# Filler matmuls on the tensor engine at start-up, before the first scores and before the expert phase, with one new semaphore raised from the scatter code

A Trainium2 kernel in raw Bass, reviewed for correctness before it was run.

## The reference

~~~python
import numpy as np
import jax
import jax.numpy as jnp
def _softmax(x, axis=-1):
    return jax.nn.softmax(x, axis=axis)
def _gelu(x):
    return jax.nn.gelu(x, approximate=True)
def _silu(x):
    return jax.nn.silu(x)
def _sigmoid(x):
    return jax.nn.sigmoid(x)
def _layernorm(x, axis=-1, eps=1e-05):
    m = jnp.mean(x, axis=axis, keepdims=True)
    v = jnp.var(x, axis=axis, keepdims=True)
    return (x - m) / jnp.sqrt(v + eps)
def _scatter_add(tgt, idx, src, axis=0):
    return tgt.at[idx].add(src)
def _segment_sum(src, seg, n):
    return jax.ops.segment_sum(src, seg, n)
kernel_name = 'mk_adaln_d1_jaxref_r8_9ca452'
def setup_inputs(seed: int=0):
    np.random.seed(seed)
    _w = jnp.asarray
    def _L0_attn_setup():
        import jax, jax.numpy as jnp
        import numpy as np
        B, T, C, H = (2, 256, 128, 16)
        D_K = C // H
        key = jax.random.key(seed)
        kx, kq, kk, kv, ko = jax.random.split(key, 5)
        std_qkv = (2.0 / (C + H * D_K)) ** 0.5
        std_o = (2.0 / (H * D_K + C)) ** 0.5
        return {'x': jax.random.normal(kx, (B, T, C), dtype=jnp.float32), 'Q': jax.random.normal(kq, (C, H, D_K), dtype=jnp.float32) * std_qkv, 'K': jax.random.normal(kk, (C, H, D_K), dtype=jnp.float32) * std_qkv, 'V': jax.random.normal(kv, (C, H, D_K), dtype=jnp.float32) * std_qkv, 'O': jax.random.normal(ko, (H * D_K, C), dtype=jnp.float32) * std_o}
    _L0_attn_in = _L0_attn_setup()
    def _L0_ffn_setup():
        import jax, jax.numpy as jnp
        import numpy as np
        E = 8
        K = 2
        CAP_FACTOR = 1.0
        key = jax.random.key(seed)
        ks = jax.random.split(key, 5)
        B, T, C, H = (4, 256, 128, 512)
        x = jax.random.normal(ks[0], (B, T, C), dtype=jnp.float32)
        Wr = jax.random.normal(ks[1], (C, E), dtype=jnp.float32) * 0.02
        br = jnp.zeros((E,), jnp.float32)
        W1 = jax.random.normal(ks[2], (E, C, H), dtype=jnp.float32) * 0.02
        b1 = jnp.zeros((E, H), jnp.float32)
        W2 = jax.random.normal(ks[3], (E, H, C), dtype=jnp.float32) * 0.02
        b2 = jnp.zeros((E, C), jnp.float32)
        return {'x': x, 'Wr': Wr, 'br': br, 'W1': W1, 'b1': b1, 'W2': W2, 'b2': b2}
    _L0_ffn_in = _L0_ffn_setup()
    _L0_c = _w((lambda *s: np.random.randn(*s).astype(np.float32) * 0.05)(8, 128))
    _L0_wmod = _w((lambda *s: np.random.randn(*s).astype(np.float32) * 0.05)(128, 6 * 128) * 128 ** (-0.5))
    _d = {'L0_attn_x': _L0_attn_in['x'], 'L0_attn_Q': _L0_attn_in['Q'], 'L0_attn_K': _L0_attn_in['K'], 'L0_attn_V': _L0_attn_in['V'], 'L0_attn_O': _L0_attn_in['O'], 'L0_ffn_Wr': _L0_ffn_in['Wr'], 'L0_ffn_br': _L0_ffn_in['br'], 'L0_ffn_W1': _L0_ffn_in['W1'], 'L0_ffn_b1': _L0_ffn_in['b1'], 'L0_ffn_W2': _L0_ffn_in['W2'], 'L0_ffn_b2': _L0_ffn_in['b2'], 'L0_c': _L0_c, 'L0_wmod': _L0_wmod}
    _x0 = _d['L0_attn_x']
    _d['L0_attn_x'] = jax.random.normal(jax.random.fold_in(jax.random.key(seed), 1), (8, 512, 128), dtype=_x0.dtype)
    del _x0
    return _d
def reference(L0_attn_x, L0_attn_Q, L0_attn_K, L0_attn_V, L0_attn_O, L0_ffn_Wr, L0_ffn_br, L0_ffn_W1, L0_ffn_b1, L0_ffn_W2, L0_ffn_b2, L0_c, L0_wmod):
    def _L0_attn_ref(x, Q, K, V, O):
        import jax, jax.numpy as jnp
        import numpy as np
        B, T, C, H = (2, 256, 128, 16)
        D_K = C // H
        d_k = Q.shape[-1]
        q = jnp.einsum('btc,chd->bhtd', x, Q)
        k = jnp.einsum('btc,chd->bhtd', x, K)
        v = jnp.einsum('btc,chd->bhtd', x, V)
        w = jnp.einsum('bhtd,bhzd->bhtz', q, k) * d_k ** 0.5
        t = w.shape[-1]
        mask = jnp.tril(jnp.ones((t, t), dtype=bool))
        w = jnp.where(mask, w, -jnp.inf)
        w = jax.nn.softmax(w, axis=-1)
        o = jnp.einsum('bhtz,bhzd->bhtd', w, v)
        b, h, tt, dk = o.shape
        o = jnp.transpose(o, (0, 2, 1, 3)).reshape(b, tt, h * dk)
        return jnp.einsum('bti,ic->btc', o, O)
    def _L0_ffn_ref(x, Wr, br, W1, b1, W2, b2):
        import jax, jax.numpy as jnp
        import numpy as np
        E = 8
        K = 2
        CAP_FACTOR = 1.0
        B, T, C = x.shape
        N = B * T
        xf = x.reshape(N, C)
        logits = xf @ Wr + br
        topv, topi = jax.lax.top_k(logits, K)
        gates = jax.nn.softmax(topv, axis=-1)
        rw = jnp.zeros((N, E), xf.dtype).at[jnp.arange(N)[:, None], topi].set(gates)
        cap = int(N * K / E * CAP_FACTOR)
        sel = jax.nn.one_hot(topi, E, dtype=jnp.int32).sum(1)
        rank = jnp.cumsum(sel, axis=0) - sel
        keep = (sel > 0) & (rank < cap)
        tok = jnp.broadcast_to(jnp.arange(N, dtype=jnp.int32)[:, None], (N, E))
        eid = jnp.broadcast_to(jnp.arange(E, dtype=jnp.int32)[None, :], (N, E))
        rank_c = jnp.where(keep, rank, cap)
        buf = jnp.full((E, cap), N, dtype=jnp.int32)
        buf = buf.at[eid, rank_c].set(tok, mode='drop')
        xpad = jnp.concatenate([xf, jnp.zeros((1, C), xf.dtype)], axis=0)
        xg = xpad[buf]
        h = jax.nn.gelu(jnp.einsum('ecd,edh->ech', xg, W1) + b1[:, None, :], approximate=False)
        out = jnp.einsum('ech,ehd->ecd', h, W2) + b2[:, None, :]
        rw_pad = jnp.concatenate([rw, jnp.zeros((1, E), rw.dtype)], axis=0)
        w = rw_pad[buf, jnp.arange(E, dtype=jnp.int32)[:, None]]
        weighted = out * w[..., None]
        final = jnp.zeros((N + 1, C), xf.dtype).at[buf.reshape(-1)].add(weighted.reshape(-1, C))
        return final[:N].reshape(B, T, C)
    x = L0_attn_x
    mod = (_silu(L0_c) @ L0_wmod).reshape(L0_c.shape[0], 6, 1, -1)
    sa, ca, ga, sb, cb, gb = (mod[:, 0], mod[:, 1], mod[:, 2], mod[:, 3], mod[:, 4], mod[:, 5])
    ga = (2 * (ga >= 0) - 1) * jnp.maximum(jnp.abs(ga), 0.25)
    gb = (2 * (gb >= 0) - 1) * jnp.maximum(jnp.abs(gb), 0.25)
    h = _layernorm(x, axis=-1) * (1 + ca) + sa
    x = x + ga * _L0_attn_ref(h, L0_attn_Q, L0_attn_K, L0_attn_V, L0_attn_O)
    h = _layernorm(x, axis=-1) * (1 + cb) + sb
    x = x + gb * _L0_ffn_ref(h, L0_ffn_Wr, L0_ffn_br, L0_ffn_W1, L0_ffn_b1, L0_ffn_W2, L0_ffn_b2)
    return x
_drawn_inputs = setup_inputs
def setup_inputs(seed=0):
    import zlib
    import numpy as np
    out = dict(_drawn_inputs(seed))
    spreads = {'L0_ffn_br': (0.0, 0.498), 'L0_ffn_b1': (0.0, 0.8), 'L0_ffn_b2': (0.0, 0.588)}
    factors = {'L0_ffn_Wr': 4.224, 'L0_ffn_W1': 7.452, 'L0_ffn_W2': 6.787}
    for name, (base, spread) in spreads.items():
        noise = np.random.default_rng([zlib.crc32(name.encode()), seed]).standard_normal(out[name].shape)
        drawn = base * np.exp(spread * noise) if base else spread * noise
        out[name] = jnp.asarray(drawn.astype(out[name].dtype))
    for name, factor in factors.items():
        out[name] = (out[name] * factor).astype(out[name].dtype)
    return out
~~~

## The kernel before

This version passed the check below.

Parts that the change does not touch are left out, as marked.

~~~python
from contextlib import ExitStack
import concourse.bass as bass
from concourse import mybir
F32 = mybir.dt.float32
BF16 = mybir.dt.bfloat16
U32 = mybir.dt.uint32
ALU = mybir.AluOpType
ACT = mybir.ActivationFunctionType
AX = mybir.AxisListType
P = 128
B, T, C, H = 8, 512, 128, 16
D = C // H
NT = T // P
N = B * T
E = 8
FF = 512
NF = FF // P
CAP = N * 2 // E
ROW = 2 * C + 2
MOD, H2, GATE, DEST = slice(0, C), slice(C, 2 * C), 2 * C, 2 * C + 1
FAR = 1.0e6
NEG = -3.0e38
EPS = 1e-5
SCALE = float(D) ** 0.5
HALVES = 2
HH = H // HALVES
ORDER = [0, 2, 4, 6, 1, 3, 5, 7]
PARTS = 3
QROWS = PARTS * D
SROWS = PARTS * QROWS
MROW = SROWS
LROWS = SROWS + PARTS
LOADS = 16 * 2 * PARTS
KPARTS = 2 * PARTS - 1
UNITS = ([(0, p, 1) for p in range(8)] + [(1, p, 1) for p in range(8)]
         + [(2, p, 2) for p in range(0, 8, 2)] + [(3, p, 4) for p in range(0, 8, 4)])
UH = len(UNITS)
UB = HALVES * UH
GROUPS = [range(0, 4), range(4, 8), range(8, 12), range(12, 16), range(16, 20), range(20, 22)]
GB = HALVES * len(GROUPS)
SRING = 3
TRING = 3
PRING = UH // 2
FILLS = 16
ZEROS = 8
FILL_AT = [UB + 4 + 7 * i for i in range(FILLS)] + [UB + 124 + 13 * i for i in range(ZEROS)]
# ... lines 47 to 56 left out
SCORE, SHIFT = UB, 88
OUT = SHIFT + UB
ROUTE = OUT + UB
LAST = ROUTE + 57
# ... lines 61 to 66 left out
PV_AT = [SHIFT + g for g in (8, 12, 15, 19, 23, 25, 29, 33, 37, 44, 47, 46)]
AT = {
# ... lines 69 to 79 left out
R_LOG = 42
R_TOP1, R_LOG2, R_TOP2, R_GAP = (42, 42, 43, 43, 44), 46, (47, 47, 48, 48, 49), 49
R_SEL, R_SWAP, R_IDS, R_DEN, R_ONE, R_TWO, R_RANK = 49, 52, 54, 53, 54, 57, 55
SCATTER_AT = [ROUTE + g for g in (20, 21, 33, 37, 38, 47, 48, 53)]
M_USES = {
# ... lines 85 to 96 left out
def adaln_moe_kernel(nc, x, wq, wk, wv, wo, wr, br, w1, b1, w2, b2, cT, wmod, out):
    ctx = ExitStack()
    with ctx:
        def sb(name, shape, dt=F32):
            return ctx.enter_context(nc.sbuf_tensor(name, shape, dt))
        def sem(name):
            return ctx.enter_context(nc.semaphore(name))
        modd = nc.dram_tensor("mod_dram", [B, 4 * C], F32).ap()
        qd = nc.dram_tensor("q_dram", [PARTS, P, T], BF16).ap()
        kd = nc.dram_tensor("k_dram", [KPARTS, P, T], BF16).ap()
        slots = nc.dram_tensor("slots_dram", [E * CAP, ROW], F32).ap()
        picks = nc.dram_tensor("picks_dram", [2 * N, C], F32).ap()
# ... lines 109 to 139 left out
        upper = sb("upper", [P, P], BF16)
        onesb = sb("onesb", [P, P], BF16)
        erev = sb("erev", [P, E])
        tokid = sb("tokid", [P, 2, NT])
        vhalf = sb("vhalf", [P, NT])
        empty = sb("empty", [P, ROW])
        zeros = sb("zeros", [P, T])
# ... lines 147 to 160 left out
        k32 = sb("k32", [P, T])
        qpart = sb("qpart", [P, PARTS, T], BF16)
        kpart = sb("kpart", [P, PARTS, T], BF16)
        vtmp = sb("vtmp", [P, NT, C])
        negmax = sb("negmax", [P, 2, 4, HH])
        negrest = sb("negrest", [P, 2, 4, HH])
        mparts = sb("mparts", [P, 2, 4, PARTS, HH], BF16)
        mT = sb("mT", [PARTS * HH, 2, T], BF16)
        oS = sb("oS", [P, 2, T])
        rsum = sb("rsum", [P, 2, 16, 2])
# ... lines 171 to 189 left out
        carry = sb("carry", [P, E])
        prod = sb("prod", [P, 2, NT, E])
        myrank = sb("myrank", [P, 2, NT])
        myslot = sb("myslot", [P, 2, NT])
        over = sb("over", [P, 2, NT])
        index = sb("index", [P, 2, 2, NT], U32)
        qf = qrows[:, :, :, :].rearrange("p a h t -> p (a h t)").bitcast(F32)
        kf = krows[:, :, :, :].rearrange("p a h t -> p (a h t)").bitcast(F32)
        hid = qf[:, 0:2 * NF * T].rearrange("p (a k t) -> p a k t", a=2, k=NF)
        slotT = qf[:, 4096:4096 + 2 * T].rearrange("p (a t) -> p a t", a=2)
        ysum = qf[:, 5120:5120 + T].rearrange("p (j c) -> p j c", j=NT)
        yout = qf[:, 5632:5632 + 2 * T].rearrange("p (a j c) -> p a j c", a=2, j=NT)
        two = kf.rearrange("p (b k j c) -> p b k j c", b=B, k=2, j=NT)
        slotin = prob[:, :, :].rearrange("p a t -> p (a t)")[:, 0:4 * NT * ROW]\
            .rearrange("p (a j c) -> p a j c", a=4, j=NT)
        dest = sb("dest", [P, 4, NT], U32)
        ps = ctx.enter_context(nc.psum_tensor("ps", [P, 8, T], F32))
        SB_, TB, OB, M = 0, SRING, SRING + TRING, SRING + TRING + 1
        mb = ps[:, M, :].bitcast(BF16)
        names = """masks_set maskrow0 x0_in x_in wqkv_in wo_in mod_w_in route_w_in b_in prefilled zeroed mod_stored modB_in
        c_exp c_set modT_mm modrow_mm mod_T mod_row mod_sgn mod_abs mod_max mod_out
        consts ident0 consts_b carry0 ones_set ones_in vclear vones
        s1_bn s1_var s1_v s1_rstd s1_off s1_norm s1_tr h1_ready
        q_mm k_mm v_mm v_copied q1 q2 q3 qr k1 k2 k3 kr v_placed
        q_stored k_stored half0_loaded half1_loaded
        scored maxed n1 nr n2 n3 m_tr m_copied mrow0_in mrow1_in
        shifted expd masked pved o_copied o_tr o_rec o_norm oT_tr oT_copied proj_mm wo_ga x1_done
        s2_bn s2_var s2_v s2_rstd s2_off s2_norm h2_a h2_b rows_b h2T_tr h2T_copied logit_mm
        r_log r_top1 r_eq1 r_pick1 r_best1 r_swap r_hot1 r_log2 r_top2 r_eq2 r_pick2 r_best2 r_hot2 r_sel
        g_gap g_exp g_den g_one g_two id_set rank_mm r_rank r_carry r_prod r_myrank r_myslot
        r_over r_index scattered0 scattered1 id_next table_in
        w_in0 w_in1 slot_in0 slot_in1 slot_in2 slot_in3 slot_tr slot_T hid_mm hid_done y_mm y_add y_done dest_done
        picked0 picked1 gb_in0 gb_in1 x2_low x2 out_done""".split()
        S = {n: sem(n) for n in names}
        two_in = [sem(f"two_in{b}") for b in range(B)]
        low_in = [sem(f"low_in{b}") for b in range(0, B, 4)]
        block = ctx.enter_context(nc.Block())
        def earlier(b, back=1):
            return b >= back
        def down_bank(n, j):
            return (5, 6, 7, 4)[j] if n == 2 * E - 1 else 4 + n % 2
        @block.sync
        def _(sp):
            sp.dma_start(xall[:, 0], x[0].rearrange("(j p) c -> p j c", p=P)).then_inc(S["x0_in"], 16)
            sp.dma_start(cT_sb[:, :], cT).then_inc(S["mod_w_in"], 16)
            sp.dma_start(wmod_sb, wmod).then_inc(S["mod_w_in"], 16)
            sp.dma_start(wq_sb[:, :], wq).then_inc(S["wqkv_in"], 16)
            sp.dma_start(wk_sb[:, :], wk).then_inc(S["wqkv_in"], 16)
            sp.dma_start(wv_sb[:, :], wv).then_inc(S["wqkv_in"], 16)
            sp.dma_start(xall[:, 1:B], x[1:B].rearrange("b (j p) c -> p b j c", p=P)).then_inc(S["x_in"], 16)
            sp.dma_start(wo_sb[:, :], wo).then_inc(S["wo_in"], 16)
            sp.dma_start(wr_sb[:, :], wr).then_inc(S["route_w_in"], 16)
            sp.dma_start(br_sb[:, :], br.partition_broadcast(P)).then_inc(S["route_w_in"], 16)
            sp.dma_start(b1_sb[:, :], b1).then_inc(S["b_in"], 16)
            sp.dma_start(b2_sb[:, :, :], b2.partition_broadcast(P)).then_inc(S["b_in"], 16)
            sp.wait_ge(S["ones_set"], 1)
            for z in range(2):
                sp.dma_start(krows[MROW:LROWS, z].rearrange("p h (n m) -> p (h n) m", m=P),
                             onesb[0:PARTS, None, :].to_broadcast([PARTS, H * NT, P])).then_inc(S["ones_in"], 16)
            def load_modulation():
                sp.wait_ge(S["mod_out"], 3)
# ... lines 251 to 253 left out
            def store_parts(b):
                if earlier(b):
                    sp.wait_ge(S["half0_loaded"], LOADS * b)
                    sp.wait_ge(S["half1_loaded"], LOADS * b)
                for a in range(PARTS):
                    sp.wait_ge(S[f"q{a + 1}"], b + 1)
                    sp.dma_start(qd[a], qpart[:, a]).then_inc(S["q_stored"], 16)
                for a in range(PARTS):
                    sp.wait_ge(S[f"k{a + 1}"], b + 1)
                    for i in range(a, KPARTS, PARTS):
                        sp.dma_start(kd[i], kpart[:, a]).then_inc(S["k_stored"], 16)
            def load_rows(b, half):
                par, heads = b % 2, slice(half * HH, (half + 1) * HH)
                done = S["half0_loaded" if half == 0 else "half1_loaded"]
                sp.wait_ge(S["q_stored"], 16 * PARTS * (b + 1))
                for j in range(PARTS):
                    sp.dma_start(qrows[j * QROWS:(j + 1) * QROWS, par, heads].rearrange("p h t -> p (h t)"),
                                 qd.rearrange("a (d h) t -> (a d) h t", d=D)[:, heads].rearrange("p h t -> p (h t)"))\
                      .then_inc(done, 16)
                sp.wait_ge(S["k_stored"], 16 * KPARTS * (b + 1))
                for j in range(PARTS):
                    sp.dma_start(krows[j * QROWS:(j + 1) * QROWS, par, heads].rearrange("p h t -> p (h t)"),
                                 kd[j:j + PARTS].rearrange("a (d h) t -> (a d) h t", d=D)[:, heads]
                                 .rearrange("p h t -> p (h t)")).then_inc(done, 16)
            def load_maxima(b, half):
                par, heads = b % 2, slice(half * HH, (half + 1) * HH)
                sp.wait_ge(S["m_copied"], 2 * b + half + 1)
                for i in range(PARTS):
                    sp.dma_start(qrows[MROW + i:MROW + i + 1, par, heads],
                                 mT[i * HH:(i + 1) * HH, half]).then_inc(S[f"mrow{half}_in"], 16)
            def load_gb(b):
# ... lines 285 to 288 left out
                sp.dma_start(rows[:, b % 2, :, :, MOD].rearrange("p k j c -> p (k j) c"),
                             modB[:, b, None, 3 * C:4 * C].to_broadcast([P, 2 * NT, C]))\
                  .then_inc(S[f"gb_in{b % 2}"], 16)
            def copy_row(b):
# ... lines 293 to 329 left out
                    sp.wait_ge(S["dest_done"], n - 3)
                sp.dma_start(slotin[:, n % 4], slots[n * T:(n + 1) * T, :].rearrange("(j p) c -> p j c", p=P))\
                  .then_inc(S[f"slot_in{n % 4}"], 16)
            def load_expert(e):
                if e >= 2:
                    sp.wait_ge(S["y_mm"], 2 * e - 2)
                sp.dma_start(w1_sb[:, e % 2], w1[e]).then_inc(S[f"w_in{e % 2}"], 16)
                sp.dma_start(w2_sb[:, e % 2], w2[e].rearrange("(k p) c -> p k c", p=P)).then_inc(S[f"w_in{e % 2}"], 16)
            sp.wait_ge(S["o_copied"], 2 * B)
            load_expert(0)
            load_expert(1)
            for par in range(2):
                sp.wait_ge(S[f"scattered{par}"], 16 * 2 * NT * (B // 2))
            for n in range(2 * E):
                load_slots(n)
                if n >= 4 and n % 2 == 0:
                    load_expert(n // 2)
            pv = picks.rearrange("(k b p j) c -> b k p j c", k=2, b=B, p=P)
            for k, e in ((0, E - 1), (1, E)):
                for par in range(2):
                    sp.wait_ge(S[f"picked{par}"], 16 * NT * e)
                for b in range(B):
                    sp.dma_start(two[:, b, k], pv[b, k]).then_inc(two_in[b] if k else low_in[b // 4], 16)
            for b in range(B):
                sp.wait_ge(S["x2"], b + 1)
                sp.dma_start(out[b].rearrange("(j p) c -> p j c", p=P), xall[:, b]).then_inc(S["out_done"], 16)
            sp.wait_ge(S["out_done"], 16 * B)
        @block.tensor
        def _(pe):
            mm = nc.tensor.matmul
            pe.wait_ge(S["mod_w_in"], 32)
            pe.wait_ge(S["c_set"], 3)
            for j, z in enumerate((0, 1, 3, 4)):
                last = mm(ps[:, M, j * B:(j + 1) * B], wmod_sb[:, z * C:(z + 1) * C], csilu[:, :],
                          start=True, stop=True)
            last.then_inc(S["modT_mm"], 1)
            pe.wait_ge(S["mod_T"], 4)
            pe.wait_ge(S["consts"], 7)
            pe.wait_ge(S["wqkv_in"], 48)
            def modulation_rows():
                mm(ps[0:B, OB, :], csilu[:, :], wmod_sb[:, 2 * C:6 * C], start=True, stop=True)\
                    .then_inc(S["modrow_mm"], 1)
            def m_free(name, b):
                use = m_before(name, b)
                if use:
                    pe.wait_ge(S[use[0]], use[1])
            def h1_T(b):
                pe.wait_ge(S["s1_norm"], NT * (b + 1))
                m_free("h1_T", b)
                for j in range(NT):
                    last = nc.tensor.transpose(ps[:, M, j * P:(j + 1) * P], l1[:, j, :], ident[:, :])
                last.then_inc(S["s1_tr"], 1)
            def queries(b):
                pe.wait_ge(S["h1_ready"], b + 1)
                m_free("q", b)
                mm(ps[:, M, :], wq_sb[:, :], h1T[:, :], start=True, stop=True).then_inc(S["q_mm"], 1)
            def keys(b):
                m_free("k", b)
                mm(ps[:, M, :], wk_sb[:, :], h1T[:, :], start=True, stop=True).then_inc(S["k_mm"], 1)
            def value_rows(b):
                m_free("v", b)
                for j in range(NT):
                    last = mm(ps[:, M, j * P:(j + 1) * P], h1T[:, j * P:(j + 1) * P], wv_sb[:, :],
                              start=True, stop=True)
                last.then_inc(S["v_mm"], 1)
            def maxima_T(b, half):
                pe.wait_ge(S["n3"], 2 * b + half + 1)
                m_free(f"m{half}", b)
                for j in range(NT):
                    last = nc.tensor.transpose(mb[0:PARTS * HH, j * P:(j + 1) * P],
                                               mparts[:, half, j].rearrange("p a h -> p (a h)"), identb[:, :])
                last.then_inc(S["m_tr"], 1)
            def score(b, s):
# ... lines 403 to 408 left out
                if not back or earlier(b):
                    pe.wait_ge(S["maxed"], UB * (b - back) + before + 1)
                bank = ps[:, SB_ + ring(s, SRING), :]
                for i in range(nh):
                    h = half * HH + pos + i
                    last = mm(bank[:, i * w:(i + 1) * w], qrows[0:SROWS, b % 2, h, qb * P:(qb + 1) * P],
                              krows[0:SROWS, b % 2, h, 0:w], start=(i == 0), stop=(nh == 1), skip_group_check=True)
                if nh == 1:
                    last.then_inc(S["scored"], 1)
                    return
                diag = bank[:, 0:nh * w].rearrange("p (n w) -> p n w", n=nh)[:, :, qb * P:w]
                mm(diag, identb[:, :], mask[:, 0:nh, :], start=False, stop=True,
                   skip_group_check=True).then_inc(S["scored"], 1)
            def shifted(b, s):
                half, (kind, pos, nh) = s // UH, UNITS[s % UH]
# ... lines 424 to 429 left out
                if not back or earlier(b):
                    pe.wait_ge(S["expd"], UB * (b - back) + before + 1)
                bank = ps[:, TB + ring(s, TRING), :]
                for i in range(nh):
                    h = half * HH + pos + i
                    last = mm(bank[:, i * w:(i + 1) * w], krows[0:LROWS, b % 2, h, kind * P:(kind + 1) * P],
                              qrows[0:LROWS, b % 2, h, kind * P:T], start=True, stop=True)
                last.then_inc(S["shifted"], 1)
            def values(b, half, g):
# ... lines 439 to 446 left out
                for v in GROUPS[g]:
                    kind, pos, nh = UNITS[v]
                    w = width(kind)
                    for i in range(nh):
                        grp, slt = (pos + i) % 4, (pos + i) // 4
                        head = half * HH + ORDER[pos + i]
                        last = mm(ps[32 * grp:32 * grp + 32, OB, kind * P:T], vpad[:, b % 2, kind, head, :],
                                  prob[:, (half * UH + v) % PRING, i * w:(i + 1) * w],
                                  start=(kind == 0 and slt == 0), stop=(kind == 3 and slt == 1),
                                  skip_group_check=True)
                last.then_inc(S["pved"], 1)
            def sums_T(b, half):
# ... lines 459 to 470 left out
            def project(b):
# ... lines 472 to 474 left out
                for j in range(NT):
                    last = mm(ps[:, M, j * P:(j + 1) * P], oT[:, j * P:(j + 1) * P], wo_ga[:, :],
                              start=True, stop=True)
                last.then_inc(S["proj_mm"], 1)
            def h2_T(b):
# ... lines 480 to 484 left out
            def logits(b):
# ... lines 486 to 489 left out
                for j in range(NT):
                    last = mm(ps[:, M, j * E:(j + 1) * E], h2T[:, j * P:(j + 1) * P], wr_sb[:, :],
                              start=True, stop=True)
                last.then_inc(S["logit_mm"], 1)
            def ranks(b):
                pe.wait_ge(S["r_sel"], b + 1)
                m_free("rank", b)
                for j in range(NT + 1):
                    reg = ps[:, M, j * E:(j + 1) * E]
                    for k in range(j):
                        last = mm(reg, onesb[:, :], sel[:, k, :], start=(k == 0), stop=(j == NT and k == j - 1))
                    if j < NT:
                        last = mm(reg, upper[:, :], sel[:, j, :], start=(j == 0), stop=True)
                last.then_inc(S["rank_mm"], 1)
            def m_due(n, name):
                return due(n, AT[name])
            def step(n):
                b = m_due(n, "m1")
                if b is not None:
                    maxima_T(b, 1)
                b = m_due(n, "o1_T")
                if b is not None:
                    sums_T(b, 1)
                b = m_due(n, "rank")
                if b is not None:
                    ranks(b)
                b = m_due(n, "o_T")
                if b is not None:
                    heads_T(b)
                b = m_due(n, "h1_T")
                if b is not None:
                    h1_T(b)
                b = m_due(n, "q")
                if b is not None:
                    queries(b)
                b = m_due(n, "k")
                if b is not None:
                    keys(b)
                b = m_due(n, "proj")
                if b is not None:
                    project(b)
                b = m_due(n, "v")
                if b is not None:
                    value_rows(b)
                    if b == 0:
                        modulation_rows()
                b = m_due(n, "o0_T")
                if b is not None:
                    sums_T(b, 0)
                b = m_due(n, "m0")
                if b is not None:
                    maxima_T(b, 0)
                b = m_due(n, "h2_T")
                if b is not None:
                    h2_T(b)
                b = m_due(n, "logit")
                if b is not None:
                    logits(b)
                b, s = unit(n, SCORE)
                if b is not None:
                    score(b, s)
                b, s = unit(n, SHIFT)
                if b is not None:
                    shifted(b, s)
                for z, g in enumerate(PV_AT):
                    b = due(n, g)
                    if b is not None:
                        values(b, z // len(GROUPS), z % len(GROUPS))
            for n in range(UB * (B - 1) + LAST):
                step(n)
            def up(n):
                if n % 2 == 0:
                    pe.wait_ge(S[f"w_in{n // 2 % 2}"], 32 * (n // 4 + 1))
                pe.wait_ge(S["slot_T"], n + 1)
                for k in range(NF):
                    if n:
                        pe.wait_ge(S["hid_done"], NF * (n - 1) + k + 1)
                    mm(ps[:, k, :], w1_sb[:, n // 2 % 2, k * P:(k + 1) * P], slotT[:, n % 2, :],
                       start=True, stop=True).then_inc(S["hid_mm"], 1)
            def slots_T(n):
                pe.wait_ge(S[f"slot_in{n % 4}"], 16 * (n // 4 + 1))
                if n:
                    pe.wait_ge(S["slot_T"], n)
                for j in range(NT):
                    last = nc.tensor.transpose(ps[:, 6, j * P:(j + 1) * P], slotin[:, n % 4, j, H2], ident[:, :])
                last.then_inc(S["slot_tr"], 1)
            def down(n):
                pe.wait_ge(S["hid_done"], NF * (n + 1))
                if n >= 2:
                    pe.wait_ge(S["y_add"], n - 1)
                for j in range(NT):
                    for k in range(NF):
                        last = mm(ps[:, down_bank(n, j), j * P:(j + 1) * P], hid[:, n % 2, k, j * P:(j + 1) * P],
                                  w2_sb[:, n // 2 % 2, k, :], start=(k == 0), stop=(k == NF - 1))
                    if n == 2 * E - 1 or j == NT - 1:
                        last.then_inc(S["y_mm"], 1)
            pe.wait_ge(S["r_carry"], B)
            pe.wait_ge(S["maxed"], UB * B)
            pe.wait_ge(S["expd"], UB * B)
            pe.wait_ge(S["o_copied"], 2 * B)
            slots_T(0)
            slots_T(1)
            up(0)
            for n in range(2 * E):
                if n + 1 < 2 * E - 1:
                    up(n + 1)
                if n + 2 < 2 * E:
                    slots_T(n + 2)
                if n == 2 * E - 1:
                    up(n)
                    pe.wait_ge(S["slot_T"], 2 * E)
                    pe.wait_ge(S["y_add"], 2 * E - 1)
                down(n)
        @block.scalar
        def _(act):
            fn = nc.scalar.activation
            act.wait_ge(S["mod_w_in"], 32)
            fn(csig[:, :], cT_sb[:, :], ACT.Exp, scale=-1.0).then_inc(S["c_exp"], 1)
            def h1_copy(b):
                if not earlier(b):
                    act.wait_ge(S["mod_T"], 4)
                act.wait_ge(S["s1_tr"], b + 1)
                fn(h1T[:, :], ps[:, M, :], ACT.Identity, bias=saT[:, b:b + 1],
                   scale=caT[:, b:b + 1]).then_inc(S["h1_ready"], 1)
            def normalised(b, z, l_, x_, off, rstd):
                act.wait_ge(S[f"s{z}_off"], b + 1)
                if earlier(b):
                    act.wait_ge(S["s1_tr" if z == 1 else "h2T_tr"], b)
                    if z == 2:
                        act.wait_ge(S["h2_a"], b)
                for j in range(NT):
                    fn(l_[:, j, :], x_[:, j, :], ACT.Identity, bias=off[:, j:j + 1], scale=rstd[:, j:j + 1])\
                        .then_inc(S[f"s{z}_norm"], 1)
            def first_part(b, z, part):
                act.wait_ge(S[z + "_mm"], b + 1)
                if earlier(b):
                    act.wait_ge(S[z + "_stored"], 16 * (PARTS if z == "q" else KPARTS) * b)
                fn(part[:, 0, :], ps[:, M, :], ACT.Copy).then_inc(S[z + "1"], 1)
            def second_part(b, z, z32, part):
                act.wait_ge(S[z + "r"], b + 1)
                if earlier(b):
                    act.wait_ge(S[z + "_stored"], 16 * (PARTS if z == "q" else KPARTS) * b)
                fn(part[:, 1, :], z32[:, :], ACT.Copy).then_inc(S[z + "2"], 1)
            def copy_values(b):
# ... lines 634 to 641 left out
            def copy_maxima(b, half):
                act.wait_ge(S["m_tr"], 2 * b + half + 1)
                if earlier(b):
                    act.wait_ge(S[f"mrow{half}_in"], 48 * b)
                fn(mT[:, half, :], mb[0:PARTS * HH, 0:T], ACT.Copy).then_inc(S["m_copied"], 1)
            def exps(b, s):
                half, (kind, pos, nh) = s // UH, UNITS[s % UH]
# ... lines 649 to 748 left out
            act.wait_ge(S["g_two"], B)
            fn(gexp[:, 0:1], gexp[:, 0:1], ACT.Gelu).then_inc(S["table_in"], 1)
            def gelu(n, q, e):
                if not earlier(n):
# ... lines 753 to 762 left out
        def _(dve):
# ... lines 764 to 816 left out
            def maximum(b, s):
# ... lines 818 to 829 left out
                red(negmax[:, half, NT - 1 - kind, pos:pos + nh],
                    ps[:, SB_ + ring(s, SRING), 0:nh * w].rearrange("p (n w) -> p n w", n=nh),
                    AX.X, ALU.max, negate=True).then_inc(S["maxed"], 1)
            def split_maxima(b, half, n):
                z = 2 * b + half
# ... lines 835 to 850 left out
            def normalise(b, half, n):
# ... lines 852 to 858 left out
                else:
# ... lines 860 to 866 left out
                    tt(dst[:, :, :, D * i:D * i + D], src[:, :, :, (D + 1) * i:(D + 1) * i + D],
                       rs[:, :, :, i:i + 1].to_broadcast([P, NT, 4, D]), ALU.mult).then_inc(S["o_norm"], 1)
            def add_projection(b):
                dve.wait_ge(S["proj_mm"], b + 1)
# ... lines 871 to 881 left out
            def route(b, s):
# ... lines 883 to 934 left out
                if s == R_IDS:
                    dve.wait_ge(S["r_swap"], b + 1)
                    dve.wait_ge(S["id_next"], b + 1)
                    if earlier(b, 2):
                        dve.wait_ge(S[f"scattered{b % 2}"], 16 * 2 * NT * (b // 2))
# ... lines 940 to 970 left out
                if s == R_RANK + 2:
                    dve.wait_ge(S["r_prod"], b + 1)
                    if earlier(b):
                        dve.wait_ge(S["r_over"], b)
                        dve.wait_ge(S["r_myslot"], b)
                    red(myrank[:, :, :], prod[:, :, :, :], AX.X, ALU.add).then_inc(S["r_myrank"], 1)
                if s == R_RANK + 3:
                    dve.wait_ge(S["r_myrank"], b + 1)
                    if earlier(b):
                        dve.wait_ge(S["r_index"], b)
                    stt(myslot[:, :, :], best[:, :, :], -float(CAP), myrank[:, :, :], ALU.mult, ALU.add)\
                        .then_inc(S["r_myslot"], 1)
                    ts(over[:, :, :], myrank[:, :, :], float(CAP), FAR, ALU.is_ge, ALU.mult).then_inc(S["r_over"], 1)
                if s == R_RANK + 4:
                    dve.wait_ge(S["r_over"], b + 1)
                    dve.wait_ge(S["r_myslot"], b + 1)
                    if earlier(b, 2):
                        dve.wait_ge(S[f"scattered{b % 2}"], 16 * 2 * NT * (b // 2))
                    stt(index[:, u], over[:, :, :], float(E * CAP), myslot[:, :, :], ALU.add, ALU.add)\
                        .then_inc(S["r_index"], 1)
            def step(n):
                if n == 2:
# ... lines 993 to 1047 left out
            def add_bias(n):
# ... lines 1049 to 1051 left out
                tt(ysum, ps[:, 4 + n % 2, :].rearrange("p (j c) -> p j c", j=NT),
                   b2_sb[:, n // 2:n // 2 + 1, :].to_broadcast([P, NT, C]), ALU.add).then_inc(S["y_add"], 1)
                dve.wait_ge(S["y_add"], n + 1)
            def add_bias_of(n, j):
# ... lines 1056 to 1094 left out
        def _(pool):
            sel_, tt, ts = nc.gpsimd.affine_select, nc.gpsimd.tensor_tensor, nc.gpsimd.tensor_scalar
            ms = nc.gpsimd.memset
            ms(ident[:, :], 0.0).then_inc(S["ident0"], 1)
            ms(identb[:, :], 0.0).then_inc(S["ident0"], 1)
            ms(mask[:, :, :], 0.0).then_inc(S["ident0"], 1)
            ms(upper[:, :], 1.0).then_inc(S["ident0"], 1)
            ms(empty[:, :], 0.0).then_inc(S["ident0"], 1)
            ms(onesb[:, :], 1.0).then_inc(S["ones_set"], 1)
            ms(vhalf[:, :], -0.5).then_inc(S["consts"], 1)
            ms(zeros[:, :], 0.0).then_inc(S["consts"], 1)
            pool.wait_ge(S["ident0"], 5)
            ms(empty[:, DEST:DEST + 1], FAR).then_inc(S["consts"], 1)
            sel_(out=ident[:, :], in_=ident[:, :], compare_op=ALU.not_equal, fill=1.0, base=0,
                 pattern=[[-1, P]], channel_multiplier=1).then_inc(S["consts"], 1)
            sel_(out=identb[:, :], in_=identb[:, :], compare_op=ALU.not_equal, fill=1.0, base=0,
                 pattern=[[-1, P]], channel_multiplier=1).then_inc(S["consts"], 1)
            ms(maskrow[:, :], 0.0).then_inc(S["maskrow0"], 1)
            pool.wait_ge(S["maskrow0"], 1)
            sel_(out=maskrow[:, T - P:T], in_=maskrow[:, T - P:T], compare_op=ALU.is_ge, fill=NEG, base=0,
# ... lines 1115 to 1119 left out
            nc.gpsimd.iota(erev[:, :], [[-1, E]], base=E, channel_multiplier=0,
                           allow_small_or_imprecise_dtypes=True).then_inc(S["consts_b"], 1)
            nc.gpsimd.iota(tokid[:, :, :], [[N, 2], [1, NT]], base=0, channel_multiplier=NT,
                           allow_small_or_imprecise_dtypes=True).then_inc(S["id_next"], 1)
            def clear_values():
                ms(vpad[:, :, :, :, :], 0.0).then_inc(S["vclear"], 1)
                pool.wait_ge(S["vclear"], 1)
                vslot = vpad[:, :, :, :, :].rearrange("p a j (x i) c -> p (a j x) i c", i=2)
                for i in range(2):
                    ms(vslot[:, :, i, (D + 1) * i + D], 1.0).then_inc(S["vones"], 1)
            def deviation(b, z, mv, v, rstd, off):
                pool.wait_ge(S[f"s{z}_var"], b + 1)
# ... lines 1132 to 1135 left out
                pool.wait_ge(S[f"s{z}_v"], 2 * b + 2)
                tt(rstd[:, :], v[:, :], vhalf[:, :], ALU.pow).then_inc(S[f"s{z}_rstd"], 1)
                pool.wait_ge(S[f"s{z}_rstd"], b + 1)
                tt(off[:, :], off[:, :], rstd[:, :], ALU.mult).then_inc(S[f"s{z}_off"], 1)
            def third_part(b, z, z32, part):
                pool.wait_ge(S[z + "2"], b + 1)
                if earlier(b):
                    pool.wait_ge(S[z + "_stored"], 16 * (PARTS if z == "q" else KPARTS) * b)
                tt(part[:, 2, :], z32[:, :], part[:, 1, :], ALU.subtract).then_inc(S[z + "3"], 1)
            def gate_projection(b):
# ... lines 1146 to 1167 left out
                blk = prob[:, s % PRING, 0:nh * w].rearrange("p (n w) -> p n w", n=nh)[:, :, 0:P]
                sel_(out=blk, in_=blk, compare_op=ALU.is_ge, fill=0.0, base=0,
                     pattern=[[0, nh], [1, P]], channel_multiplier=-1).then_inc(S["masked"], 1)
            def h2_scale(b):
                pool.wait_ge(S["s2_norm"], NT * (b + 1))
                if earlier(b):
                    pool.wait_ge(S["h2_b"], b)
                tt(h2[:, :, :], l2[:, :, :], modB[:, b:b + 1, 2 * C:3 * C].to_broadcast([P, NT, C]),
                   ALU.mult).then_inc(S["h2_a"], 1)
            def h2_add(b):
                pool.wait_ge(S["h2_a"], b + 1)
                if earlier(b, 2):
                    pool.wait_ge(S[f"scattered{b % 2}"], 16 * 2 * NT * (b // 2))
                    pool.wait_ge(S["rows_b"], 16 * (b - 1))
                tt(rows[:, b % 2, 0, :, H2], h2[:, :, :],
                   modB[:, b:b + 1, C:2 * C].to_broadcast([P, NT, C]), ALU.add).then_inc(S["h2_b"], 1)
            def next_ids(b):
                pool.wait_ge(S["id_set"], 2 * (b + 1))
                ts(tokid[:, :, :], tokid[:, :, :], float(T), None, ALU.add).then_inc(S["id_next"], 1)
            def scatter(b, n):
                u, (k, j) = b % 2, divmod(n, NT)
                if n == 0:
                    pool.wait_ge(S["r_index"], b + 1)
                    pool.wait_ge(S["g_two"], b + 1)
                    pool.wait_ge(S["prefilled"], 16 * FILLS)
                    pool.wait_ge(S["id_set"], 2 * (b + 1))
                    pool.wait_ge(S[f"gb_in{b % 2}"], 16 * (b // 2 + 1))
                    pool.wait_ge(S["h2_b"], b + 1)
                if n == NT:
                    pool.wait_ge(S["rows_b"], 16 * (b + 1))
                pool.indirect_dma_start(slots, bass.IndirectOffsetOnAxis(index[:, u, k, j:j + 1], 0),
                                        rows[:, u, k, j, :], None, bounds_check=E * CAP - 1,
                                        oob_is_err=False).then_inc(S[f"scattered{b % 2}"], 16)
            def step(n):
                if n == 28:
                    clear_values()
                b = due(n, AT["place"])
                if b is not None:
                    place_values(b)
                b = due(n, AT["gate_wo"])
                if b is not None:
                    gate_projection(b)
                b = due(n, AT["dev1"])
                if b is not None:
                    deviation(b, 1, l1m, l1v, l1r, l1o)
                b = due(n, AT["q3"])
                if b is not None:
                    third_part(b, "q", q32, qpart)
                b = due(n, AT["k3"])
                if b is not None:
                    third_part(b, "k", k32, kpart)
                b = due(n, AT["dev2"])
                if b is not None:
                    deviation(b, 2, l2m, l2v, l2r, l2o)
                b = due(n, AT["h2a"])
                if b is not None:
                    h2_scale(b)
                b = due(n, AT["h2b"])
                if b is not None:
                    h2_add(b)
                b = due(n, AT["ids"])
# ... lines 1229 to 1250 left out
def kernel(L0_attn_x, L0_attn_Q, L0_attn_K, L0_attn_V, L0_attn_O, L0_ffn_Wr, L0_ffn_br, L0_ffn_W1,
# ... lines 1252 to 1275 left out
    aps = [nc.dram_tensor(n, a.shape, mybir.dt.from_np(a.dtype), kind="ExternalInput").ap()
           for n, a in arrays.items()]
    out = nc.dram_tensor("out_0", (B, T, C), F32, kind="ExternalOutput").ap()
# ... lines 1279 to 1282 left out
~~~

## The change

The tensor engine's clock falls back when the array sits idle, so the matmuls after a long wait run at half rate. The change fills three known waits with products of the all-ones matrix: the wait for the modulation weights, the wait for the first batch's query and key parts to reach DRAM, and the wait for the last token scatters. The results go to PSUM banks that hold nothing live and are never read. A new semaphore `sent_most`, raised by a harmless rewrite of `vhalf` halfway through the last batch's scatters, times the third burst.

~~~diff
--- before.py
+++ after.py
@@ -216,9 +216,9 @@
         shifted expd masked pved o_copied o_tr o_rec o_norm oT_tr oT_copied proj_mm wo_ga x1_done
         s2_bn s2_var s2_v s2_rstd s2_off s2_norm h2_a h2_b rows_b h2T_tr h2T_copied logit_mm
         r_log r_top1 r_eq1 r_pick1 r_best1 r_swap r_hot1 r_log2 r_top2 r_eq2 r_pick2 r_best2 r_hot2 r_sel
         g_gap g_exp g_den g_one g_two id_set rank_mm r_rank r_carry r_prod r_myrank r_myslot
-        r_over r_index scattered0 scattered1 id_next table_in
+        r_over r_index scattered0 scattered1 sent_most id_next table_in
         w_in0 w_in1 slot_in0 slot_in1 slot_in2 slot_in3 slot_tr slot_T hid_mm hid_done y_mm y_add y_done dest_done
         picked0 picked1 gb_in0 gb_in1 x2_low x2 out_done""".split()
         S = {n: sem(n) for n in names}
         two_in = [sem(f"two_in{b}") for b in range(B)]
@@ -356,8 +356,13 @@
             sp.wait_ge(S["out_done"], 16 * B)
         @block.tensor
         def _(pe):
             mm = nc.tensor.matmul
+            def idle_products(n, bank):
+                for _ in range(n):
+                    mm(ps[:, bank, :], onesb[:, :], onesb[:, None, :].to_broadcast([P, T // P, P]), start=True, stop=True)
+            pe.wait_ge(S["ones_set"], 1)
+            idle_products(10, SB_)
             pe.wait_ge(S["mod_w_in"], 32)
             pe.wait_ge(S["c_set"], 3)
             for j, z in enumerate((0, 1, 3, 4)):
                 last = mm(ps[:, M, j * B:(j + 1) * B], wmod_sb[:, z * C:(z + 1) * C], csilu[:, :],
@@ -532,8 +537,12 @@
                 if b is not None:
                     value_rows(b)
                     if b == 0:
                         modulation_rows()
+                        pe.wait_ge(S["q_stored"], 16 * PARTS)
+                        idle_products(8, SB_)
+                        pe.wait_ge(S["k_stored"], 16 * KPARTS)
+                        idle_products(8, SB_)
                 b = m_due(n, "o0_T")
                 if b is not None:
                     sums_T(b, 0)
                 b = m_due(n, "m0")
@@ -586,8 +595,13 @@
             pe.wait_ge(S["r_carry"], B)
             pe.wait_ge(S["maxed"], UB * B)
             pe.wait_ge(S["expd"], UB * B)
             pe.wait_ge(S["o_copied"], 2 * B)
+            last = 16 * 2 * NT * (B // 2)
+            pe.wait_ge(S["sent_most"], 1)
+            idle_products(14, M)
+            pe.wait_ge(S["scattered1"], last)
+            idle_products(12, M)
             slots_T(0)
             slots_T(1)
             up(0)
             for n in range(2 * E):
@@ -1194,8 +1208,10 @@
                     pool.wait_ge(S[f"gb_in{b % 2}"], 16 * (b // 2 + 1))
                     pool.wait_ge(S["h2_b"], b + 1)
                 if n == NT:
                     pool.wait_ge(S["rows_b"], 16 * (b + 1))
+                    if b == B - 1:
+                        ms(vhalf[:, :], -0.5).then_inc(S["sent_most"], 1)
                 pool.indirect_dma_start(slots, bass.IndirectOffsetOnAxis(index[:, u, k, j:j + 1], 0),
                                         rows[:, u, k, j, :], None, bounds_check=E * CAP - 1,
                                         oob_is_err=False).then_inc(S[f"scattered{b % 2}"], 16)
             def step(n):
~~~

## The check

The check is the build for the chip, then a run in the instruction-level simulator with its race detector on. The run must end, and the outputs must be finite and agree with the reference within bounds. The ways it can end:

A. it passes
B. a data race: two accesses to the same memory (SBUF, PSUM or DRAM) that nothing orders, a PSUM bank conflict among them
C. a semaphore race: a wait that different increments can meet, or an increment or clear that is not ordered with a wait and can change what the wait sees
D. deadlock or hang: instructions wait on each other for ever, whether the build finds the cycle, the simulator stops, or the run times out
E. NaN or inf turns up in an output or on the way
F. wrong values: finite, but they differ from the reference by more than the check allows
G. a read of memory that was never written or still holds another tile's data, or an access out of bounds
H. the build refuses the kernel: no space, an operand or instruction that the hardware rules do not allow, or a check of the builder such as low-precision accumulation
I. the chip stops the program with an error

## The review, before the run

**Operands.** `idle_products` reads only `onesb`. Pool writes it once, with `ms(onesb[:, :], 1.0).then_inc(S["ones_set"], 1)`, and the new `pe.wait_ge(S["ones_set"], 1)` precedes the first read. The output is 512 fp32, exactly one bank. The moving operand has 4 × 128 = 512 elements with a zero step, and both operands are bf16. The output is 2-D and the moving operand 3-D. The visible 3-D case, `mm(diag, identb, mask[:, 0:nh, :])`, has a 3-D output, so a builder demanding equal shapes would refuse this. Element counts agree, so that is unlikely.

**Bank 0 at start.** `SB_` is 0. Its first other user is `score(0, 0)` at step `SCORE` = 44. Start-up work uses banks M = 7 and OB = 6. Each filler has `start=True, stop=True`, so no group stays open, and `score` begins with `start=(i == 0)`.

**Bank 0 after `value_rows(0)`.** This is safe only if v(0) runs before step 44; otherwise the fillers overwrite scores that DVE's `maximum` is reading. `AT` is not shown, but the shown code bounds it.
- `h1T` has one buffer, and from batch 1 on `h1_copy` waits only for `s1_tr`. So v(0) must precede `h1_T(1)`, 44 steps after `h1_T(0)`.
- The calls in `step` look sorted by step modulo 44: m1, rank (about 11), h1_T, q, k, proj, v, o0_T, m0 (after score step 66, so about 22 to 30), logit (about 41).
- q(0) and k(0) must precede 44, so v(0) falls near step 20 to 28. No score is in flight then.

**New waits on `q_stored` and `k_stored`.** `store_parts(0)` makes 3 query DMAs (48) and 2 + 2 + 1 = 5 key DMAs (80). The waits ask for 16·3 and 16·5, which only the full batch can reach. Batch 1's stores need `q(1)` and `k(1)`, later in PE's stream.

For deadlock, q1 to q3 and k1 to k3 need `q_mm` and `k_mm`, both issued earlier on PE. `v_mm` and `modrow_mm` also precede the waits. `score(0, 0)` already needed these stores through the row loads, and no other batch-0 matmul lies between. No cycle appears.

**Bank 7 before the experts.** The last user of M is `ranks(7)`. Its groups are all closed: j < 4 ends with `upper` and `stop=True`, and j = 4 stops at k = 3. The reader of the totals is covered by `pe.wait_ge(S["r_carry"], B)`.

The rank reader is covered too. `sent_most` follows Pool's `wait_ge(S["r_index"], b + 1)` for b = 7, and `r_index` depends on `r_myslot`, `r_myrank`, `r_prod` and `r_rank`. Earlier M users were released before each next use by `m_free`, the modulation columns at start-up by `pe.wait_ge(S["mod_T"], 4)`. In the expert phase bank 7 is written only by `down(15)` at j = 2, later on the same engine, with a fresh start.

**`sent_most` and `scattered1`.** The branch `b == B - 1` with `n == NT` is taken once, giving 1. `scattered1` receives 4 odd batches × 8 scatters × 16 = 512, equal to `last`. SP already waits for the same 512 before loading slots. Those scatters need nothing that PE issues after its main loop, so there is no cycle. `scattered0` is not waited on here and need not be.

**`vhalf` rewrite.** The visible reader is Pool's own `tt(rstd, v, vhalf, ALU.pow)`. Pool waits `s{z}_rstd` straight after it, so every read is complete before the memset. `deviation(7, 2)` precedes the last batch's scatters, because h2 and routing depend on it. The value is unchanged. A reader on another engine in a hidden line that nothing orders before the memset would be a race, but the pow exponent has no other evident use.

**Other checks.**
- The semaphore total becomes about 155, below the 256 on the core that the Trainium skill's overview page gives, of which some are reserved.
- `last` as an integer does not collide, because the helper functions bind their own.
- Filler values are finite (128) and feed nothing.
- Back-to-back writes to one bank come from one engine, and the skill's TensorE page says matmuls complete in program order.

The place that deserves the least trust is the burst after `modulation_rows()`, since its safety rests on the hidden `AT["v"]`.

Chances: A 87%, B 4%, C 1%, D 3%, E 0.5%, F 0.5%, G 0.5%, H 3%, I 0.5%.

Forecast: A.

## The result

The version passed the check.

## An earlier try

An earlier version of this change failed with a semaphore race:

~~~text
SemaphoreRace: PE (I-3719) waits for semaphore $220 scattered1 >= 432, which can be met by Pool (I-9261) (incremented it to 400), Pool (I-9264) (incremented it to 416), Pool (I-9267) (incremented it to 432) and also by Pool (I-9277) (incremented it to 480), Pool (I-9280) (incremented it to 496), Pool (I-9283) (incremented it to 512): on hardware the wait may pass after either.
~~~

From that version to this one:

~~~diff
--- before.py
+++ after.py
@@ -211,19 +211,19 @@
         consts ident0 consts_b carry0 ones_set ones_in vclear vones
         s1_bn s1_var s1_v s1_rstd s1_off s1_norm s1_tr h1_ready
         q_mm k_mm v_mm v_copied q1 q2 q3 qr k1 k2 k3 kr v_placed
         q_stored k_stored half0_loaded half1_loaded
         scored maxed n1 nr n2 n3 m_tr m_copied mrow0_in mrow1_in
         shifted expd masked pved o_copied o_tr o_rec o_norm oT_tr oT_copied proj_mm wo_ga x1_done
         s2_bn s2_var s2_v s2_rstd s2_off s2_norm h2_a h2_b rows_b h2T_tr h2T_copied logit_mm
         r_log r_top1 r_eq1 r_pick1 r_best1 r_swap r_hot1 r_log2 r_top2 r_eq2 r_pick2 r_best2 r_hot2 r_sel
         g_gap g_exp g_den g_one g_two id_set rank_mm r_rank r_carry r_prod r_myrank r_myslot
-        r_over r_index scattered0 scattered1 id_next table_in
+        r_over r_index scattered0 scattered1 sent_most id_next table_in
         w_in0 w_in1 slot_in0 slot_in1 slot_in2 slot_in3 slot_tr slot_T hid_mm hid_done y_mm y_add y_done dest_done
         picked0 picked1 gb_in0 gb_in1 x2_low x2 out_done""".split()
         S = {n: sem(n) for n in names}
         two_in = [sem(f"two_in{b}") for b in range(B)]
         low_in = [sem(f"low_in{b}") for b in range(0, B, 4)]
         block = ctx.enter_context(nc.Block())
         def earlier(b, back=1):
             return b >= back
         def down_bank(n, j):
@@ -591,19 +591,19 @@
                         last = mm(ps[:, down_bank(n, j), j * P:(j + 1) * P], hid[:, n % 2, k, j * P:(j + 1) * P],
                                   w2_sb[:, n // 2 % 2, k, :], start=(k == 0), stop=(k == NF - 1))
                     if n == 2 * E - 1 or j == NT - 1:
                         last.then_inc(S["y_mm"], 1)
             pe.wait_ge(S["r_carry"], B)
             pe.wait_ge(S["maxed"], UB * B)
             pe.wait_ge(S["expd"], UB * B)
             pe.wait_ge(S["o_copied"], 2 * B)
             last = 16 * 2 * NT * (B // 2)
-            pe.wait_ge(S["scattered1"], last - 16 * 5)
+            pe.wait_ge(S["sent_most"], 1)
             idle_products(14, M)
             pe.wait_ge(S["scattered1"], last)
             idle_products(12, M)
             slots_T(0)
             slots_T(1)
             up(0)
             for n in range(2 * E):
                 if n + 1 < 2 * E - 1:
                     up(n + 1)
@@ -1203,18 +1203,20 @@
                 if n == 0:
                     pool.wait_ge(S["r_index"], b + 1)
                     pool.wait_ge(S["g_two"], b + 1)
                     pool.wait_ge(S["prefilled"], 16 * FILLS)
                     pool.wait_ge(S["id_set"], 2 * (b + 1))
                     pool.wait_ge(S[f"gb_in{b % 2}"], 16 * (b // 2 + 1))
                     pool.wait_ge(S["h2_b"], b + 1)
                 if n == NT:
                     pool.wait_ge(S["rows_b"], 16 * (b + 1))
+                    if b == B - 1:
+                        ms(vhalf[:, :], -0.5).then_inc(S["sent_most"], 1)
                 pool.indirect_dma_start(slots, bass.IndirectOffsetOnAxis(index[:, u, k, j:j + 1], 0),
                                         rows[:, u, k, j, :], None, bounds_check=E * CAP - 1,
                                         oob_is_err=False).then_inc(S[f"scattered{b % 2}"], 16)
             def step(n):
                 if n == 28:
                     clear_values()
                 b = due(n, AT["place"])
                 if b is not None:
                     place_values(b)
~~~

## Which parts matter

Each of these was run through the same check:

- the change without its part at lines 536 to 536 (from `b = m_due(n, "o0_T")`) of the kernel before: passed the check
- the change without its part at lines 590 to 590 (from `slots_T(0)`) of the kernel before: passed the check

## Why

**The wait inside the last scatters decides most.** Each scatter adds 16 to `scattered{b % 2}`. Batches 1, 3 and 5 bring `scattered1` to 3 × 8 × 16 = 384, and batch 7 takes it from 384 to 512.

The earlier try waited for `last - 16 * 5` = 432, that is, three of batch 7's eight scatters. Nothing orders those scatters among themselves. The race detector named the scatters to 400, 416 and 432, and also those to 480, 496 and 512, as able to meet the wait. The value did not say which scatters had landed.

The passing version differs from that try only here. It waits for `sent_most` >= 1, which has one source: the memset under `if n == NT` and `if b == B - 1`, reached once. The memset runs on Pool after four scatters have been issued, so it marks a place in Pool's stream and not a completion. That is enough, because the fillers read nothing the scatters write. The later wait for 512 stays legal because 512 is the sum of all of the semaphore's increments.

**The memset's target.** `vhalf` is read by `tt(rstd[:, :], v[:, :], vhalf[:, :], ALU.pow)`. Pool follows that with `pool.wait_ge(S[f"s{z}_rstd"], b + 1)`, so no printed read is still running when the memset comes. The value stays -0.5. A target that another engine might still be reading could have raced.

**`q_stored` and `k_stored`.** Batch 0 gives three query DMAs and 2 + 2 + 1 = 5 key DMAs. The waits for 48 and 80 therefore ask for the whole batch. Batch 1 cannot add to either count early, since its parts come from `queries(1)` and `keys(1)`, later in PE's stream. A wait for 16 or 32 would have had the same shape as the wait that failed.

**Order on PE.** In `step`, q, k and v of batch 0 are issued before the new waits, and so is `modulation_rows()`. The storing chain behind the waits needs `q_mm` and `k_mm`, which come earlier. The pass shows there is no cycle.

**Banks.** Fillers leave 128.0 in every word of their bank and set its written-bits. In bank 0 this is harmless because `score` opens with `start=(i == 0)`, which clears the bits of the bank. Without that, the scores would add to the filler values (not run).

In bank 7 the raise of `sent_most` comes after Pool's `pool.wait_ge(S["r_index"], b + 1)` for batch 7. PE also waits `pe.wait_ge(S["r_carry"], B)`. So the ranks of the last batch have been read before the third burst, if the link from the rank read to `r_prod`, which is in lines left out, holds; the race detector found no conflict there. The next writer of bank 7 is `down(15)` at j = 2, on PE, with `start=(k == 0)`.

**Parts left out.** The change passed without its part at line 536 and without its part at line 590. Neither part is needed to pass the check, and neither hides a fault of the other. The start-up burst was not left out in any run.

**Not settled.** The tables that place `value_rows(0)` and release bank 7 are in lines left out. That the burst into bank 0 precedes `score(0, 0)` at step 44 is an inference. The pass shows that no access conflicted and that the values agree; it does not give the step.

## On a chip

The pass says nothing of whether the fillers raise or hold the array's clock. The Trainium skill's TensorE page says the clock follows a free-running activity window of about 3.4 µs, so the gain depends on how long the waits last on a chip. No run shown measures time.

## The review in hindsight

The forecast was right. The deciding step was counting each wait against its whole source: 48 and 80 as values "which only the full batch can reach", `sent_most` as a branch "taken once, giving 1", and 512 as all of `scattered1`. That is the property the earlier try lacked with 432, so the low chance for C was well founded.

One step is weaker than its wording. "v(0) falls near step 20 to 28" rests on the calls in `step` looking sorted by step modulo 44. The printed bound, that v(0) precedes `h1_T(1)`, does not by itself place it before step 44. The review did name this as the place that deserves the least trust, and the table that would settle it is in lines left out.

## What to carry to other kernels

When a wait is added on a semaphore that several DMAs raise, compare its value with the sum of a batch whose successors cannot start early. A value in the middle of unordered DMAs is a semaphore race, even if the waiter reads none of their data. To time something by progress in the issuing stream, use a separate semaphore raised once by an engine instruction there, as `sent_most` is. It marks issue and not landing, so a reader of what the DMAs write still needs proof that they have landed, such as the wait for their full sum. For matmuls whose results are never read, check that the bank's last reader is done and that the next real group opens with `start`.
